# A change to a kernel

A Trainium2 kernel in raw Bass. Each change is traced through the code before it is run; then its result is given, and at the end why.

## The inputs

From the reference program:

~~~python
kernel_name = 'mk_dlrm_tower_d1_rec_r8_5889e6'
~~~

The reference program's inputs, by name, type and shape:

~~~text
dense_ctx: float32 [512, 16]
ids: int32 [512, 32]
tbl_0: float32 [1250, 64]
tbl_1: float32 [1250, 64]
tbl_2: float32 [12500, 64]
tbl_3: float32 [1250, 64]
tbl_4: float32 [12500, 64]
tbl_5: float32 [1250, 64]
tbl_6: float32 [12500, 64]
tbl_7: float32 [1250, 64]
tbl_8: float32 [1000, 64]
tbl_9: float32 [12500, 64]
tbl_10: float32 [125000, 64]
tbl_11: float32 [1250, 64]
tbl_12: float32 [1250, 64]
tbl_13: float32 [12500, 64]
tbl_14: float32 [12500, 64]
tbl_15: float32 [125000, 64]
tbl_16: float32 [1250, 64]
tbl_17: float32 [1000, 64]
tbl_18: float32 [1250, 64]
tbl_19: float32 [125000, 64]
tbl_20: float32 [1250, 64]
tbl_21: float32 [1000, 64]
tbl_22: float32 [1250, 64]
tbl_23: float32 [12500, 64]
tbl_24: float32 [1250, 64]
tbl_25: float32 [1250, 64]
tbl_26: float32 [1250, 64]
tbl_27: float32 [1250, 64]
tbl_28: float32 [1250, 64]
tbl_29: float32 [1250, 64]
tbl_30: float32 [1250, 64]
tbl_31: float32 [1250, 64]
W_top1: float32 [272, 512]
b_top1: float32 [512]
W_top2: float32 [512, 256]
b_top2: float32 [256]
W_top3: float32 [256, 1]
L0_rec_kernel: float32 [64, 496, 64]
L0_rec_W: float32 [256, 496]
L0_rec_b: float32 [256]
~~~

## The kernel

This version passes the check below.

~~~python
from contextlib import ExitStack
import concourse.bass as bass
from concourse import mybir
F32 = mybir.dt.float32
F32R = mybir.dt.float32r
U32 = mybir.dt.uint32
I32 = mybir.dt.int32
ALU = mybir.AluOpType
ACT = mybir.ActivationFunctionType
P = 128
BATCH = 512
FIELDS = 32
EMB = 64
D1 = 256
CTX = 16
H1, H2 = 512, 256
BT = BATCH // P
CHUNKS = FIELDS // 2
CHUNK_ORDER = list(range(CHUNKS))
FIELD = [2 * k + f for k in CHUNK_ORDER for f in range(2)]
ONE_HOT = (0, )
FIELDS_FIRST = [0, 1]
V_ROWS = 125
SPLITS_FIRST = 1
OH_RING = 4
TILES = [(c, i) for c in range(CHUNKS) for i in range(2 * c + 1)]
NT = len(TILES)
GROUPS = NT // 2
COLS = 4
SLOTS = 16
WIN = COLS * SLOTS
WINS = NT // WIN
KS = 8
SLICES = NT // KS
K_RAW = 3
K_RING = 8
POOL_FROM = 12
EARLY = 6
VECTOR_LEAD = 64
POOL_LEAD = 40
T_RING = 3
LEAD = 4
E_RING = 3
G_RING = 4
LATE = SLICES - 8
CTX_ROWS = 96
PROD_RING = 4
def pair_index(i, j):
    return i * FIELDS - i * (i + 1) // 2 + (j - i - 1)
GATHERED = [c for c in range(CHUNKS) if c not in ONE_HOT]
FIELDS_ORDER = FIELDS_FIRST + [c for c in range(CHUNKS) if c not in FIELDS_FIRST]
def last_group(c):
    return ((c + 1) ** 2 - 1) // 2
def plan():
    steps, slices, chunks = [], 0, 0
    for g in range(GROUPS):
        room = (2 * g - KS) // KS + K_RING
        while chunks < CHUNKS and (chunks < len(FIELDS_FIRST) or
                                   chunks * chunks - min(LEAD, max(0, 2 * chunks - 2)) <= 2 * g + 1):
            early = EARLY * (chunks - 1) // 2 if chunks >= len(FIELDS_FIRST) else SPLITS_FIRST if chunks else 0
            while slices < min(POOL_FROM, room, early):
                steps.append(("split", slices))
                slices += 1
            c = FIELDS_ORDER[chunks]
            steps.append(("one_hot" if c in ONE_HOT else "fields", c))
            chunks += 1
        while slices < SLICES and KS * slices <= 2 * g + 1 + KS:
            steps.append(("split", slices))
            slices += 1
        steps.append(("group", g))
        lead = VECTOR_LEAD if slices < POOL_FROM else POOL_LEAD
        if g % 4 == 3 and slices < min(SLICES, room, (2 * g + lead) // KS):
            steps.append(("split", slices))
            slices += 1
    return steps
def build(nc, ids, ids_t, iota, pick, tables, kern, w_pairs, b_int, ctx_rows, w_ctx_rows, w1, b1, w2, b2, w3, ident, selector, out):
    steps = plan()
    with ExitStack() as ctx:
        def sb(name, shape, dt=F32):
            return ctx.enter_context(nc.sbuf_tensor(name, shape, dt))
        def sem(name):
            return ctx.enter_context(nc.semaphore(name))
        ids_sb = sb("ids_sb", [P, BT, FIELDS], U32)
        gathered = sb("gathered", [P, G_RING, BT, 2 * EMB])
        table_raw = sb("table_raw", [V_ROWS, 2, 10 * EMB])
        table_split = sb("table_split", [V_ROWS, 2, 10, 2 * EMB], F32R)
        one_hot = sb("one_hot", [V_ROWS, OH_RING, BATCH], F32R)
        iota_sb = sb("iota_sb", list(iota.shape))
        pick_sb = sb("pick_sb", [P, 3 * EMB], F32R)
        x_split = sb("x_split", [P, FIELDS, BATCH], F32R)
        partner = sb("partner", [P, E_RING, BATCH])
        k_raw = sb("k_raw", [P, K_RAW, KS * P])
        k_hi = sb("k_hi", [P, K_RING, KS, P], F32R)
        k_lo = sb("k_lo", [P, K_RING, KS, P], F32R)
        prod = sb("prod", [P, PROD_RING, 2, BATCH])
        pair_sums = sb("pair_sums", [P, WINS, BATCH])
        ids_raw, ids_f = pair_sums[0:V_ROWS, 0:2].bitcast(I32), pair_sums[0:V_ROWS, 2:4]
        ident_sb = sb("ident_sb", [P, P])
        sel_sb = sb("sel_sb", [P, 2 * 32 - 2])
        w_pairs_raw = k_raw[:, 0, :].rearrange("p (w n) -> p w n", n=D1)
        ctx_split = sb("ctx_split", [CTX_ROWS, BATCH], F32R)
        w_ctx_split = sb("w_ctx_split", [CTX_ROWS, H1], F32R)
        w1_sb = gathered[:, 0:2].rearrange("p r t n -> p (r t n)").rearrange("p (k n) -> p k n", n=H1)
        w2_sb = gathered[:, 2:4].rearrange("p r t n -> p (r t n)").rearrange("p (k n) -> p k n", n=H2)
        w3_sb = sb("w3_sb", [P, H2 // P])
        b_int_sb = sb("b_int_sb", [P, D1 // P])
        b1_sb = sb("b1_sb", [P, H1 // P])
        b2_sb = sb("b2_sb", [P, H2 // P])
        h1_sb = prod[:, 0:2].rearrange("p a b n -> p (a b) n")
        h2_sb, y_sb = prod[:, 2], prod[0:1, 3, 0]
        pick_raw = prod[:, 2, 0, 0:3 * EMB]
        ctx_raw, w_ctx_raw = prod[0:CTX_ROWS, 3, 0], prod[0:CTX_ROWS, 3, 1]
        def late(s, n):
            return [k[:, s % K_RING].rearrange("p k m -> p (k m)").rearrange("p (a n) -> p a n", n=n)
                    for k in (k_hi, k_lo)]
        w1_hi, w1_lo = late(LATE, H1)
        wp_hi, wp_lo = late(LATE + 1, D1)
        sums_hi, sums_lo = zip(*(late(LATE + 2 + k, BATCH) for k in range(2)))
        z_hi, z_lo = late(LATE + 4, BATCH)
        t_ps = ctx.enter_context(nc.psum_tensor("t_ps", [P, T_RING, 2, BATCH], F32))
        tp_ps = ctx.enter_context(nc.psum_tensor("tp_ps", [P, BATCH], F32))
        sum_ps = ctx.enter_context(nc.psum_tensor("sum_ps", [P, BATCH], F32))
        ids_in = sem("ids_in")
        ident_in = sem("ident_in")
        top_in = sem("top_in")
        ctx_in = sem("ctx_in")
        pick_in = sem("pick_in")
        iota_in = sem("iota_in")
        pick_ready = sem("pick_ready")
        ctx_rounded = sem("ctx_rounded")
        ctx_ready = sem("ctx_ready")
        late_rounded = sem("late_rounded")
        late_ready = sem("late_ready")
        last_rounded = sem("last_rounded")
        last_ready = sem("last_ready")
        z_rounded = sem("z_rounded")
        late_in = sem("late_in")
        raw_in = [sem(f"raw_in{r}") for r in range(K_RAW)]
        rows_in = [sem(f"rows_in{r}") for r in range(G_RING)]
        k_rounded = sem("k_rounded")
        k_ready_v = sem("k_ready_v")
        k_ready_p = sem("k_ready_p")
        def wait_split(engine, s):
            if s < POOL_FROM:
                engine.wait_ge(k_ready_v, s + 1)
            else:
                engine.wait_ge(k_ready_p, s - POOL_FROM + 1)
        turned = sem("turned")
        table_in = [sem(f"table_in{k}") for k in range(2)]
        table_rounded = sem("table_rounded")
        table_ready = sem("table_ready")
        one_hot_ready = sem("one_hot_ready")
        one_hot_used = sem("one_hot_used")
        rows_picked = sem("rows_picked")
        x_kept = sem("x_kept")
        small, before = [], 0
        for c in [c for c in FIELDS_ORDER if c in ONE_HOT]:
            for f in range(2):
                per = tables[FIELD[2 * c + f]].shape[0] // V_ROWS
                small.append((FIELD[2 * c + f], per, 0 if per == 10 else 10, before))
                before += per
        def small_of(c, f):
            return 2 * [c for c in FIELDS_ORDER if c in ONE_HOT].index(c) + f
        def load_small(engine, k):
            field, per, _, _ = small[k]
            if k >= 2:
                engine.wait_ge(table_ready, k - 1)
            engine.dma_start(table_raw[:, k % 2, 0:per * EMB],
                             tables[field].rearrange("(p r) e -> p (r e)", r=per)).then_inc(table_in[k % 2], 16)
            engine.dma_start(ids_raw[:, k % 2, :], ids_t[field:field + 1, :].broadcast_to([V_ROWS, BATCH])
                             ).then_inc(table_in[k % 2], 16)
        def wait_bank(engine, c):
            k = FIELDS_ORDER.index(c)
            if k >= 1:
                last = FIELDS_ORDER[k - 1]
                if last in ONE_HOT:
                    engine.wait_ge(partner_ready, k)
                else:
                    engine.wait_ge(high_ready, 2 * GATHERED.index(last) + 2)
        def wait_x(engine, c):
            gathered_by = len([a for a in GATHERED if a <= c])
            picked_by = len([a for a in ONE_HOT if a <= c])
            if gathered_by:
                engine.wait_ge(low_ready, 2 * gathered_by)
            if picked_by:
                engine.wait_ge(x_kept, 2 * picked_by)
        high_ready = sem("high_ready")
        low_ready = sem("low_ready")
        partner_ready = sem("partner_ready")
        t_ready = sem("t_ready")
        prod_ready = sem("prod_ready")
        prod_used = sem("prod_used")
        window_kept = sem("window_kept")
        z_done = sem("z_done")
        z_kept = sem("z_kept")
        h1_done = sem("h1_done")
        h1_kept_a = sem("h1_kept_a")
        h1_kept_v = sem("h1_kept_v")
        h2_done = sem("h2_done")
        h2_kept_a = sem("h2_kept_a")
        h2_kept_v = sem("h2_kept_v")
        y_done = sem("y_done")
        y_kept = sem("y_kept")
        stored = sem("stored")
        block = ctx.enter_context(nc.Block())
        TOP = [
               (w3_sb[:], w3), (b_int_sb[:], b_int), (b1_sb[:], b1), (b2_sb[:], b2)]
        n_top = 16 * len(TOP)
        def late_splits():
            yield w1_hi, w1_lo, w1_sb
            yield wp_hi, wp_lo, w_pairs_raw
            yield sums_hi[0], sums_lo[0], pair_sums[:, 0:2]
            yield sums_hi[1][:, 0:1], sums_lo[1][:, 0:1], pair_sums[:, 2:3]
        @block.sync
        def _(sp):
            sp.dma_start(ids_sb[:], ids.bitcast(U32).rearrange("(t p) f -> p t f", p=P)).then_inc(ids_in, 16)
            def load_slice(s):
                if s >= K_RAW:
                    wait_split(sp, s - K_RAW)
                for half in range(2):
                    sp.dma_start(k_raw[half * EMB:(half + 1) * EMB, s % K_RAW, :],
                                 kern[:, s * KS * P:(s + 1) * KS * P]).then_inc(raw_in[s % K_RAW], 16)
            load_small(sp, 0)
            sp.dma_start(iota_sb[:], iota).then_inc(iota_in, 16)
            load_small(sp, 1)
            sp.dma_start(ident_sb[:], ident).then_inc(ident_in, 16)
            sp.dma_start(sel_sb[:], selector).then_inc(ident_in, 16)
            sp.dma_start(ctx_raw, ctx_rows).then_inc(ctx_in, 16)
            sp.dma_start(w_ctx_raw, w_ctx_rows).then_inc(ctx_in, 16)
            sp.dma_start(pick_raw, pick).then_inc(pick_in, 16)
            for s in range(SLICES):
                load_slice(s)
                if s == K_RING:
                    for dst, src in TOP:
                        sp.dma_start(dst, src).then_inc(top_in, 16)
            wait_split(sp, SLICES - 1)
            sp.dma_start(w_pairs_raw, w_pairs).then_inc(late_in, 16)
            sp.wait_ge(turned, len(GATHERED))
            sp.dma_start(w1_sb, w1[0:D1].rearrange("(k p) n -> p k n", p=P)).then_inc(late_in, 16)
            sp.dma_start(w2_sb, w2.rearrange("(k p) n -> p k n", p=P)).then_inc(late_in, 16)
            sp.wait_ge(y_kept, 1)
            sp.dma_start(out.rearrange("b a -> a b"), y_sb).then_inc(stored, 16)
            sp.wait_ge(stored, 16)
        @block.gpsimd
        def _(pool):
            pool.wait_ge(ids_in, 16)
            def gather(n):
                if n >= G_RING:
                    pool.wait_ge(turned, n - G_RING + 1)
                for f in range(2):
                    field = FIELD[2 * GATHERED[n] + f]
                    for t in range(BT):
                        pool.indirect_dma_start(
                            gathered[:, n % G_RING, t, f * EMB:(f + 1) * EMB], None, tables[field],
                            bass.IndirectOffsetOnAxis(ap=ids_sb[:, t, field:field + 1], axis=0),
                        ).then_inc(rows_in[n % G_RING], 16)
            for n in range(G_RING - 1):
                gather(n)
            for kind, n in steps:
                if kind == "fields" and GATHERED.index(n) + G_RING - 1 < len(GATHERED):
                    gather(GATHERED.index(n) + G_RING - 1)
                if kind == "split" and n >= POOL_FROM:
                    pool.wait_ge(k_rounded, n + 1)
                    hi = k_hi[:, n % K_RING].rearrange("p k m -> p (k m)")
                    lo = k_lo[:, n % K_RING].rearrange("p k m -> p (k m)")
                    pool.tensor_tensor(lo, k_raw[:, n % K_RAW, :], hi.bitcast(F32), ALU.subtract).then_inc(k_ready_p, 1)
            for n, (hi, lo, whole) in enumerate(late_splits()):
                pool.wait_ge(late_rounded, n + 1)
                pool.tensor_tensor(lo, whole, hi.bitcast(F32), ALU.subtract).then_inc(late_ready, 1)
        @block.tensor
        def _(pe):
            def turn(c):
                n = GATHERED.index(c)
                if n == 0:
                    pe.wait_ge(ident_in, 32)
                pe.wait_ge(rows_in[n % G_RING], 2 * BT * 16 * (n // G_RING + 1))
                wait_bank(pe, c)
                for t in range(BT):
                    mm = pe.transpose(tp_ps[:, t * P:(t + 1) * P], gathered[:, n % G_RING, t], ident_sb[:])
                mm.then_inc(turned, 1)
            def pick_rows(c):
                wait_bank(pe, c)
                for f in range(2):
                    k = small_of(c, f)
                    _, per, _, first = small[k]
                    pe.wait_ge(table_ready, k + 1)
                    if f == 1:
                        pe.wait_ge(x_kept, k)
                    for r in range(per):
                        pe.wait_ge(one_hot_ready, first + r + 1)
                        pe.matmul(tp_ps[:], table_split[:, k % 2, r, :], one_hot[:, (first + r) % OH_RING, :],
                                  start=(r == 0), stop=(r == per - 1)).then_inc(one_hot_used, 1)
                pe.wait_ge(x_kept, k + 1)
                if k == 1:
                    pe.wait_ge(pick_ready, 1)
                pe.matmul(tp_ps[:], pick_sb[:, EMB:3 * EMB], x_split[:, 2 * c, :], start=True, stop=False)
                pe.matmul(tp_ps[:], pick_sb[:, 0:2 * EMB], x_split[:, 2 * c + 1, :], start=False,
                          stop=True).then_inc(rows_picked, 1)
            def products(g):
                if g >= T_RING:
                    pe.wait_ge(prod_ready, g - T_RING + 1)
                for h in range(2):
                    t = 2 * g + h
                    c, i = TILES[t]
                    s, k = t // KS, t % KS
                    if t % KS == 0:
                        wait_split(pe, s)
                    if i == 0 or (i == 1 and h == 0):
                        wait_x(pe, c)
                    pe.matmul(t_ps[:, g % T_RING, h, :], k_hi[:, s % K_RING, k, :], x_split[:, i, :], start=True, stop=False)
                    mm = pe.matmul(t_ps[:, g % T_RING, h, :], k_lo[:, s % K_RING, k, :], x_split[:, i, :],
                                   start=False, stop=True)
                mm.then_inc(t_ready, 1)
            def reduce(q):
                w, k = q // SLOTS, q % SLOTS
                pe.wait_ge(prod_ready, 2 * q + 2)
                if k == 0 and w >= 1:
                    pe.wait_ge(window_kept, w)
                for j in range(COLS):
                    t = COLS * q + j
                    mm = pe.matmul(sum_ps[32 * j:32 * j + 32, :], sel_sb[:, 30 - 2 * k:62 - 2 * k],
                                   prod[:, (t // 2) % PROD_RING, t % 2, :], start=(k == 0), stop=(k == SLOTS - 1),
                                   tile_position=(0, 32 * j))
                mm.then_inc(prod_used, 1)
            for kind, n in steps:
                if kind == "fields":
                    turn(n)
                if kind == "one_hot":
                    pick_rows(n)
                if kind == "group":
                    products(n)
                    if n % 2 == 1 and n >= 3:
                        reduce((n - 3) // 2)
            def three(out, w_hi, w_lo, x_hi, x_lo, start, stop):
                pe.matmul(out, w_hi, x_hi, start=start, stop=False)
                pe.matmul(out, w_hi, x_lo, start=False, stop=False)
                return pe.matmul(out, w_lo, x_hi, start=False, stop=stop)
            z_ps = t_ps[:, (GROUPS - 3) % T_RING]
            def z_windows(windows):
                for m in range(D1 // P):
                    for w in windows:
                        cols = slice(m * P, (m + 1) * P)
                        mm = three(z_ps[:, m, :], wp_hi[:, w, cols], wp_lo[:, w, cols], sums_hi[w // 2][:, w % 2, :],
                                   sums_lo[w // 2][:, w % 2, :], start=(w == 0), stop=(w == WINS - 1))
                    if w == WINS - 1:
                        mm.then_inc(z_done, 1)
            pe.wait_ge(late_ready, 4)
            pe.wait_ge(prod_ready, GROUPS - 2)
            z_windows(range(WINS - 1))
            reduce(GROUPS // 2 - 1)
            h1_ps = [t_ps[:, g % T_RING, h, :] for g in (GROUPS - 2, GROUPS - 1) for h in range(2)]
            pe.wait_ge(ctx_ready, 2)
            for n in range(H1 // P):
                pe.matmul(h1_ps[n], w_ctx_split[:, n * P:(n + 1) * P], ctx_split[:], start=True, stop=False)
            pe.wait_ge(last_ready, 1)
            z_windows([WINS - 1])
            for n, m in [(0, 0), (1, 0), (0, 1), (1, 1), (2, 0), (2, 1), (3, 0), (3, 1)]:
                if n == 0:
                    pe.wait_ge(z_kept, m + 1)
                cols = slice(n * P, (n + 1) * P)
                mm = three(h1_ps[n], w1_hi[:, m, cols], w1_lo[:, m, cols], z_hi[:, m, :], z_lo[:, m, :],
                           start=False, stop=(m == 1))
                if m == 1:
                    mm.then_inc(h1_done, 1)
            h2_ps = [tp_ps[:], sum_ps[:]]
            for m in range(H1 // P):
                pe.wait_ge(h1_kept_a if m % 2 == 0 else h1_kept_v, m // 2 + 1)
                for n in range(H2 // P):
                    mm = pe.matmul(h2_ps[n], w2_sb[:, m, n * P:(n + 1) * P], h1_sb[:, m, :],
                                   start=(m == 0), stop=(m == H1 // P - 1))
                    if m == H1 // P - 1:
                        mm.then_inc(h2_done, 1)
            for m in range(H2 // P):
                pe.wait_ge(h2_kept_a if m == 0 else h2_kept_v, 1)
                mm = pe.matmul(z_ps[0:1, 0, :], w3_sb[:, m:m + 1], h2_sb[:, m, :], start=(m == 0),
                               stop=(m == H2 // P - 1))
            mm.then_inc(y_done, 1)
        @block.scalar
        def _(act):
            def keep_window(w):
                act.wait_ge(prod_used, SLOTS * (w + 1))
                act.copy(pair_sums[:, w, :], sum_ps[:]).then_inc(window_kept, 1)
            def round_small(k):
                _, per, _, _ = small[k]
                act.wait_ge(table_in[k % 2], 32 * (k // 2 + 1))
                act.copy(ids_f[:, k % 2, :], ids_raw[:, k % 2, :])
                act.copy(table_split[:, k % 2, 0:per, 0:EMB],
                         table_raw[:, k % 2, 0:per * EMB].rearrange("p (r e) -> p r e", e=EMB)
                         ).then_inc(table_rounded, 1)
            for k in range(min(2, len(small))):
                round_small(k)
            if len(small) > 2:
                load_small(act, 2)
            act.wait_ge(pick_in, 16)
            act.copy(pick_sb[:], pick_raw).then_inc(pick_ready, 1)
            act.wait_ge(ctx_in, 32)
            act.copy(ctx_split[:], ctx_raw).then_inc(ctx_rounded, 1)
            act.copy(w_ctx_split[:], w_ctx_raw).then_inc(ctx_rounded, 1)
            for kind, n in steps:
                if kind == "split":
                    act.wait_ge(raw_in[n % K_RAW], 32 * (n // K_RAW + 1))
                    if n >= K_RING:
                        act.wait_ge(t_ready, (n - K_RING + 1) * KS // 2)
                    act.copy(k_hi[:, n % K_RING].rearrange("p k m -> p (k m)"), k_raw[:, n % K_RAW, :]).then_inc(k_rounded, 1)
                if kind == "one_hot":
                    for f in range(2):
                        k = small_of(n, f)
                        act.wait_ge(one_hot_used, small[k][3] + small[k][1])
                        act.copy(x_split[:, 2 * n + f, :], tp_ps[:]).then_inc(x_kept, 1)
                        if k + 2 < len(small):
                            round_small(k + 2)
                            if k + 3 < len(small) and k + 3 >= 3:
                                load_small(act, k + 3)
                    act.wait_ge(rows_picked, small_of(n, 1) // 2 + 1)
                if kind == "fields":
                    act.wait_ge(turned, GATHERED.index(n) + 1)
                if kind in ("fields", "one_hot"):
                    if n >= E_RING:
                        act.wait_ge(prod_ready, last_group(n - E_RING) + 1)
                    act.copy(partner[:, n % E_RING, :], tp_ps[:]).then_inc(partner_ready, 1)
                if kind == "fields":
                    for f in range(2):
                        rows = slice(f * EMB, (f + 1) * EMB)
                        act.copy(x_split[rows, 2 * n + f, :], tp_ps[rows, :]).then_inc(high_ready, 1)
                if kind == "group" and n % 2 == 1 and n >= 3 and (n - 3) // 2 % SLOTS == SLOTS - 1 and n < GROUPS - 1:
                    keep_window((n - 3) // 2 // SLOTS)
                if kind == "group" and n == LATE * KS // 2 + 20:
                    act.wait_ge(late_in, 48)
                    act.wait_ge(top_in, n_top)
                    act.wait_ge(t_ready, (LATE + 5) * KS // 2)
                    for hi, _, whole in late_splits():
                        act.copy(hi, whole).then_inc(late_rounded, 1)
            act.wait_ge(prod_used, SLOTS * WINS)
            act.copy(sums_hi[1][:, 1, :], sum_ps[:]).then_inc(last_rounded, 1)
            for m in range(2):
                act.wait_ge(z_done, m + 1)
                act.activation(z_hi[:, m, :], t_ps[:, (GROUPS - 3) % T_RING, m, :], ACT.Identity,
                               bias=b_int_sb[:, m:m + 1]).then_inc(z_rounded, 1)
            for m in (0, 2):
                act.wait_ge(h1_done, m + 1)
                act.activation(h1_sb[:, m, :], t_ps[:, (GROUPS - 2 + m // 2) % T_RING, m % 2, :], ACT.Relu,
                               bias=b1_sb[:, m:m + 1]).then_inc(h1_kept_a, 1)
            act.wait_ge(h2_done, 1)
            act.activation(h2_sb[:, 0, :], tp_ps[:], ACT.Relu, bias=b2_sb[:, 0:1]).then_inc(h2_kept_a, 1)
            act.wait_ge(y_done, 1)
            act.copy(y_sb, t_ps[0:1, (GROUPS - 3) % T_RING, 0, :]).then_inc(y_kept, 1)
        @block.vector
        def _(dve):
            dve.wait_ge(iota_in, 16)
            for kind, n in steps:
                if kind == "split" and n < POOL_FROM:
                    dve.wait_ge(k_rounded, n + 1)
                    hi = k_hi[:, n % K_RING].rearrange("p k m -> p (k m)")
                    lo = k_lo[:, n % K_RING].rearrange("p k m -> p (k m)")
                    dve.tensor_tensor(lo, k_raw[:, n % K_RAW, :], hi.bitcast(F32), ALU.subtract).then_inc(k_ready_v, 1)
                if kind == "one_hot":
                    for f in range(2):
                        k = small_of(n, f)
                        _, per, column, first = small[k]
                        dve.wait_ge(table_rounded, k + 1)
                        dve.tensor_tensor(table_split[:, k % 2, 0:per, EMB:],
                                          table_raw[:, k % 2, 0:per * EMB].rearrange("p (r e) -> p r e", e=EMB),
                                          table_split[:, k % 2, 0:per, 0:EMB].bitcast(F32),
                                          ALU.subtract).then_inc(table_ready, 1)
                        for r in range(per):
                            if first + r >= OH_RING:
                                dve.wait_ge(one_hot_used, first + r - OH_RING + 1)
                            dve.tensor_scalar(one_hot[:, (first + r) % OH_RING, :], ids_f[:, k % 2, :],
                                              iota_sb[:, column + r:column + r + 1], None,
                                              ALU.is_equal).then_inc(one_hot_ready, 1)
                if kind == "fields":
                    for f in range(2):
                        dve.wait_ge(high_ready, 2 * GATHERED.index(n) + f + 1)
                        rows, other = slice(f * EMB, (f + 1) * EMB), slice((1 - f) * EMB, (2 - f) * EMB)
                        dve.tensor_tensor(x_split[other, 2 * n + f, :], partner[rows, n % E_RING, :],
                                          x_split[rows, 2 * n + f, :].bitcast(F32), ALU.subtract).then_inc(low_ready, 1)
                if kind == "group":
                    if n == 0:
                        for k, (parts, raw, row) in enumerate([(ctx_split, ctx_raw, 32), (w_ctx_split, w_ctx_raw, 64)]):
                            dve.wait_ge(ctx_rounded, k + 1)
                            low = parts[row:row + CTX, :]
                            dve.tensor_tensor(low, raw[row:row + CTX, :], low.bitcast(F32), ALU.subtract).then_inc(ctx_ready, 1)
                    c0, c1 = TILES[2 * n][0], TILES[2 * n + 1][0]
                    dve.wait_ge(t_ready, n + 1)
                    if n >= PROD_RING:
                        dve.wait_ge(prod_used, (n - PROD_RING) // 2 + 1)
                    dve.wait_ge(partner_ready, FIELDS_ORDER.index(c1) + 1)
                    a, b = c0 % E_RING, c1 % E_RING
                    q = partner[:, a:a + 1, :].broadcast_to([P, 2, BATCH])
                    if b == a + 1:
                        q = partner[:, a:b + 1, :]
                    if b < a:
                        q = partner[:, ::-(E_RING - 1), :]
                    dve.tensor_tensor(prod[:, n % PROD_RING], t_ps[:, n % T_RING], q, ALU.mult).then_inc(prod_ready, 1)
            dve.wait_ge(last_rounded, 1)
            dve.tensor_tensor(sums_lo[1][:, 1, :], sum_ps[:], sums_hi[1][:, 1, :].bitcast(F32),
                              ALU.subtract).then_inc(last_ready, 1)
            dve.wait_ge(top_in, n_top)
            for m in range(2):
                dve.wait_ge(z_rounded, m + 1)
                dve.scalar_tensor_tensor(out=z_lo[:, m, :], in0=t_ps[:, (GROUPS - 3) % T_RING, m, :],
                                         scalar=b_int_sb[:, m:m + 1], in1=z_hi[:, m, :].bitcast(F32), op0=ALU.add,
                                         op1=ALU.subtract).then_inc(z_kept, 1)
            for m in (1, 3):
                dve.wait_ge(h1_done, m + 1)
                dve.tensor_scalar(h1_sb[:, m, :], t_ps[:, (GROUPS - 2 + m // 2) % T_RING, m % 2, :], b1_sb[:, m:m + 1],
                                  0.0, ALU.add, ALU.max).then_inc(h1_kept_v, 1)
            dve.wait_ge(h2_done, 2)
            dve.tensor_scalar(h2_sb[:, 1, :], sum_ps[:], b2_sb[:, 1:2], 0.0, ALU.add, ALU.max).then_inc(h2_kept_v, 1)
def kernel(**inputs):
    import numpy as np
    import concourse.bacc as bacc
    from concourse.bass_utils import run_bass_kernel_spmd
    kern = np.asarray(inputs["L0_rec_kernel"])
    w = np.asarray(inputs["L0_rec_W"])
    kern_tiles = np.zeros((EMB, NT, 2, EMB), kern.dtype)
    w_pairs = np.zeros((P, WINS, D1), w.dtype)
    for t, (c, i) in enumerate(TILES):
        for h in range(2):
            j = 2 * c + h
            if i < j:
                a, b = FIELD[i], FIELD[j]
                pair = pair_index(min(a, b), max(a, b))
                kern_tiles[:, t, h, :] = kern[:, pair, :].T if a < b else kern[:, pair, :]
                q, k = t // COLS, t // COLS % SLOTS
                w_pairs[32 * (t % COLS) + 2 * k + h, q // SLOTS, :] = w[:, pair]
    def three_times(rows):
        out = np.zeros((CTX_ROWS, rows.shape[1]), rows.dtype)
        for k in range(3):
            out[32 * k:32 * k + CTX] = rows
        return out
    selector = np.zeros((P, 62), np.float32)
    selector[0:EMB, 30] = 1
    selector[EMB:P, 31] = 1
    row_numbers = [np.arange(V_ROWS)[:, None] * per + np.arange(per) for per in (10, 8)]
    pick = np.zeros((P, 3 * EMB), np.float32)
    pick[np.arange(P), EMB + np.arange(P) % EMB] = 1
    arrays = {
        "ids_t": np.asarray(inputs["ids"]).T,
        "iota": np.concatenate(row_numbers, axis=1).astype(np.float32),
        "pick": pick,
        "ids": np.asarray(inputs["ids"]),
        **{f"tbl_{f}": np.asarray(inputs[f"tbl_{f}"]) for f in range(FIELDS)},
        "kern": kern_tiles.reshape(EMB, NT * P),
        "w_pairs": w_pairs,
        "b_int": np.asarray(inputs["L0_rec_b"]).reshape(-1, P).T,
        "ctx_rows": three_times(np.asarray(inputs["dense_ctx"]).T),
        "w_ctx_rows": three_times(np.asarray(inputs["W_top1"])[D1:]),
        "w1": np.asarray(inputs["W_top1"]),
        "b1": np.asarray(inputs["b_top1"]).reshape(-1, P).T,
        "w2": np.asarray(inputs["W_top2"]),
        "b2": np.asarray(inputs["b_top2"]).reshape(-1, P).T,
        "w3": np.asarray(inputs["W_top3"]).reshape(-1, P).T,
        "ident": np.eye(P, dtype=np.float32),
        "selector": selector,
    }
    nc = bacc.Bacc("TRN2", target_bir_lowering=False, num_devices=1)
    arrays = {f"in_{name}": np.ascontiguousarray(a) for name, a in arrays.items()}
    aps = {name[3:]: nc.dram_tensor(name, a.shape, mybir.dt.from_np(a.dtype), kind="ExternalInput").ap()
           for name, a in arrays.items()}
    tables = [aps.pop(f"tbl_{f}") for f in range(FIELDS)]
    out = nc.dram_tensor("out_y", (BATCH, 1), F32, kind="ExternalOutput").ap()
    build(nc, tables=tables, out=out, **aps)
    return run_bass_kernel_spmd(nc, [arrays], core_ids=[0]).results[0]["out_y"]
~~~

## The check

Each version is built for the chip and then run in the instruction-level simulator with its race detector on. The run must end, and the outputs must be finite and agree with the reference within bounds. A version can fail by a data race, a semaphore race, a deadlock, NaN or inf, wrong values, a read of memory that it has not written, or a refusal by the build. The simulator fills memory that was never written with NaN and refuses most reads of bytes that still belong to an earlier tile. The race detector takes semaphore waits and drains, with what follows from them, as order. Queue order serves between TensorE's matmuls and transposes, except in the row-tile case below; on another engine it does not order a compute instruction's write after an earlier compute instruction's read, whatever the distance. It also counts as data races, when nothing orders them, two engines on one PSUM bank and 32-partition quadrant, reads included; two matmuls from different row tiles of one tiling mode into one bank and quadrant; and two Pool instructions in which different Q7 cores both read or both write the same 16 partitions, the cores being counted from each operand's start partition. A wait on an engine's compute instruction covers its earlier compute instructions. Most reads of SBUF or PSUM bytes last written under another tensor's name are refused, padding included.

## Change 1, to the kernel above

~~~diff
--- before.py
+++ after.py
@@ -35,8 +35,8 @@
 K_RAW = 3
 K_RING = 8
 POOL_FROM = 12
-EARLY = 6
-VECTOR_LEAD = 64
+EARLY = 4
+VECTOR_LEAD = 32
 POOL_LEAD = 40
 T_RING = 3
 LEAD = 4
@@ -107,7 +107,7 @@
         b1_sb = sb("b1_sb", [P, H1 // P])
         b2_sb = sb("b2_sb", [P, H2 // P])
         h1_sb = prod[:, 0:2].rearrange("p a b n -> p (a b) n")
-        h2_sb, y_sb = prod[:, 2], prod[0:1, 3, 0]
+        h2_sb, y_sb = prod[:, 2], prod[:, 3, 0, 0:BT]
         pick_raw = prod[:, 2, 0, 0:3 * EMB]
         ctx_raw, w_ctx_raw = prod[0:CTX_ROWS, 3, 0], prod[0:CTX_ROWS, 3, 1]
         def late(s, n):
@@ -117,6 +117,8 @@
         wp_hi, wp_lo = late(LATE + 1, D1)
         sums_hi, sums_lo = zip(*(late(LATE + 2 + k, BATCH) for k in range(2)))
         z_hi, z_lo = late(LATE + 4, BATCH)
+        w2_hi, w2_lo = late(LATE + 5, H2)
+        h1_hi, h1_lo = zip(*(late(LATE + 6 + k, BATCH) for k in range(2)))
         t_ps = ctx.enter_context(nc.psum_tensor("t_ps", [P, T_RING, 2, BATCH], F32))
         tp_ps = ctx.enter_context(nc.psum_tensor("tp_ps", [P, BATCH], F32))
         sum_ps = ctx.enter_context(nc.psum_tensor("sum_ps", [P, BATCH], F32))
@@ -196,6 +198,8 @@
         h1_done = sem("h1_done")
         h1_kept_a = sem("h1_kept_a")
         h1_kept_v = sem("h1_kept_v")
+        h1_rounded = sem("h1_rounded")
+        h1_ready = sem("h1_ready")
         h2_done = sem("h2_done")
         h2_kept_a = sem("h2_kept_a")
         h2_kept_v = sem("h2_kept_v")
@@ -211,6 +215,7 @@
             yield wp_hi, wp_lo, w_pairs_raw
             yield sums_hi[0], sums_lo[0], pair_sums[:, 0:2]
             yield sums_hi[1][:, 0:1], sums_lo[1][:, 0:1], pair_sums[:, 2:3]
+            yield w2_hi, w2_lo, w2_sb
         @block.sync
         def _(sp):
             sp.dma_start(ids_sb[:], ids.bitcast(U32).rearrange("(t p) f -> p t f", p=P)).then_inc(ids_in, 16)
@@ -239,7 +244,7 @@
             sp.dma_start(w1_sb, w1[0:D1].rearrange("(k p) n -> p k n", p=P)).then_inc(late_in, 16)
             sp.dma_start(w2_sb, w2.rearrange("(k p) n -> p k n", p=P)).then_inc(late_in, 16)
             sp.wait_ge(y_kept, 1)
-            sp.dma_start(out.rearrange("b a -> a b"), y_sb).then_inc(stored, 16)
+            sp.dma_start(out.rearrange("(p t) a -> p (t a)", t=BT), y_sb).then_inc(stored, 16)
             sp.wait_ge(stored, 16)
         @block.gpsimd
         def _(pool):
@@ -331,49 +336,70 @@
                     products(n)
                     if n % 2 == 1 and n >= 3:
                         reduce((n - 3) // 2)
-            def three(out, w_hi, w_lo, x_hi, x_lo, start, stop):
+            def with_high(out, w_hi, w_lo, x_hi, start):
                 pe.matmul(out, w_hi, x_hi, start=start, stop=False)
-                pe.matmul(out, w_hi, x_lo, start=False, stop=False)
-                return pe.matmul(out, w_lo, x_hi, start=False, stop=stop)
+                pe.matmul(out, w_lo, x_hi, start=False, stop=False)
             z_ps = t_ps[:, (GROUPS - 3) % T_RING]
-            def z_windows(windows):
+            def z_high(w):
                 for m in range(D1 // P):
-                    for w in windows:
-                        cols = slice(m * P, (m + 1) * P)
-                        mm = three(z_ps[:, m, :], wp_hi[:, w, cols], wp_lo[:, w, cols], sums_hi[w // 2][:, w % 2, :],
-                                   sums_lo[w // 2][:, w % 2, :], start=(w == 0), stop=(w == WINS - 1))
+                    cols = slice(m * P, (m + 1) * P)
+                    with_high(z_ps[:, m, :], wp_hi[:, w, cols], wp_lo[:, w, cols], sums_hi[w // 2][:, w % 2, :],
+                              start=(w == 0))
+            def z_low(w):
+                for m in range(D1 // P):
+                    mm = pe.matmul(z_ps[:, m, :], wp_hi[:, w, m * P:(m + 1) * P], sums_lo[w // 2][:, w % 2, :],
+                                   start=False, stop=(w == WINS - 1))
                     if w == WINS - 1:
                         mm.then_inc(z_done, 1)
             pe.wait_ge(late_ready, 4)
             pe.wait_ge(prod_ready, GROUPS - 2)
-            z_windows(range(WINS - 1))
+            for w in range(WINS - 1):
+                z_high(w)
+                z_low(w)
             reduce(GROUPS // 2 - 1)
             h1_ps = [t_ps[:, g % T_RING, h, :] for g in (GROUPS - 2, GROUPS - 1) for h in range(2)]
             pe.wait_ge(ctx_ready, 2)
             for n in range(H1 // P):
                 pe.matmul(h1_ps[n], w_ctx_split[:, n * P:(n + 1) * P], ctx_split[:], start=True, stop=False)
+            pe.wait_ge(last_rounded, 1)
+            z_high(WINS - 1)
             pe.wait_ge(last_ready, 1)
-            z_windows([WINS - 1])
-            for n, m in [(0, 0), (1, 0), (0, 1), (1, 1), (2, 0), (2, 1), (3, 0), (3, 1)]:
-                if n == 0:
-                    pe.wait_ge(z_kept, m + 1)
+            z_low(WINS - 1)
+            def h1_high(n, m):
                 cols = slice(n * P, (n + 1) * P)
-                mm = three(h1_ps[n], w1_hi[:, m, cols], w1_lo[:, m, cols], z_hi[:, m, :], z_lo[:, m, :],
-                           start=False, stop=(m == 1))
-                if m == 1:
-                    mm.then_inc(h1_done, 1)
+                with_high(h1_ps[n], w1_hi[:, m, cols], w1_lo[:, m, cols], z_hi[:, m, :], start=False)
+            def h1_low(n, m):
+                return pe.matmul(h1_ps[n], w1_hi[:, m, n * P:(n + 1) * P], z_lo[:, m, :], start=False, stop=(m == 1))
+            pe.wait_ge(z_rounded, 1)
+            for n in range(H1 // P):
+                h1_high(n, 0)
+            pe.wait_ge(z_kept, 1)
+            for n in range(H1 // P):
+                h1_low(n, 0)
+            for n in range(H1 // P):
+                pe.wait_ge(z_rounded, 2)
+                h1_high(n, 1)
+                pe.wait_ge(z_kept, 2)
+                h1_low(n, 1).then_inc(h1_done, 1)
             h2_ps = [tp_ps[:], sum_ps[:]]
+            pe.wait_ge(late_ready, 5)
             for m in range(H1 // P):
-                pe.wait_ge(h1_kept_a if m % 2 == 0 else h1_kept_v, m // 2 + 1)
+                pe.wait_ge(h1_rounded, m + 1)
                 for n in range(H2 // P):
-                    mm = pe.matmul(h2_ps[n], w2_sb[:, m, n * P:(n + 1) * P], h1_sb[:, m, :],
-                                   start=(m == 0), stop=(m == H1 // P - 1))
+                    cols = slice(n * P, (n + 1) * P)
+                    with_high(h2_ps[n], w2_hi[:, m, cols], w2_lo[:, m, cols], h1_hi[m // 2][:, m % 2, :], start=(m == 0))
+                pe.wait_ge(h1_ready, m + 1)
+                for n in range(H2 // P):
+                    mm = pe.matmul(h2_ps[n], w2_hi[:, m, n * P:(n + 1) * P], h1_lo[m // 2][:, m % 2, :],
+                                   start=False, stop=(m == H1 // P - 1))
                     if m == H1 // P - 1:
                         mm.then_inc(h2_done, 1)
-            for m in range(H2 // P):
-                pe.wait_ge(h2_kept_a if m == 0 else h2_kept_v, 1)
-                mm = pe.matmul(z_ps[0:1, 0, :], w3_sb[:, m:m + 1], h2_sb[:, m, :], start=(m == 0),
-                               stop=(m == H2 // P - 1))
+            pe.wait_ge(h2_kept_a, 1)
+            pe.wait_ge(h2_kept_v, 1)
+            for t in range(BT):
+                for m in range(H2 // P):
+                    mm = pe.matmul(z_ps[:, 0, t:t + 1], h2_sb[:, m, t::BT], w3_sb[:, m:m + 1], start=(m == 0),
+                                   stop=(m == H2 // P - 1))
             mm.then_inc(y_done, 1)
         @block.scalar
         def _(act):
@@ -428,8 +454,11 @@
                     act.wait_ge(late_in, 48)
                     act.wait_ge(top_in, n_top)
                     act.wait_ge(t_ready, (LATE + 5) * KS // 2)
-                    for hi, _, whole in late_splits():
+                    for hi, _, whole in list(late_splits())[:-1]:
                         act.copy(hi, whole).then_inc(late_rounded, 1)
+                if kind == "group" and n == (LATE + 6) * KS // 2 + 1:
+                    act.wait_ge(t_ready, (LATE + 6) * KS // 2)
+                    act.copy(w2_hi, w2_sb).then_inc(late_rounded, 1)
             act.wait_ge(prod_used, SLOTS * WINS)
             act.copy(sums_hi[1][:, 1, :], sum_ps[:]).then_inc(last_rounded, 1)
             for m in range(2):
@@ -440,10 +469,13 @@
                 act.wait_ge(h1_done, m + 1)
                 act.activation(h1_sb[:, m, :], t_ps[:, (GROUPS - 2 + m // 2) % T_RING, m % 2, :], ACT.Relu,
                                bias=b1_sb[:, m:m + 1]).then_inc(h1_kept_a, 1)
+                act.copy(h1_hi[m // 2][:, 0, :], h1_sb[:, m, :]).then_inc(h1_rounded, 1)
+                act.wait_ge(h1_kept_v, m // 2 + 1)
+                act.copy(h1_hi[m // 2][:, 1, :], h1_sb[:, m + 1, :]).then_inc(h1_rounded, 1)
             act.wait_ge(h2_done, 1)
             act.activation(h2_sb[:, 0, :], tp_ps[:], ACT.Relu, bias=b2_sb[:, 0:1]).then_inc(h2_kept_a, 1)
             act.wait_ge(y_done, 1)
-            act.copy(y_sb, t_ps[0:1, (GROUPS - 3) % T_RING, 0, :]).then_inc(y_kept, 1)
+            act.copy(y_sb, t_ps[:, (GROUPS - 3) % T_RING, 0, 0:BT]).then_inc(y_kept, 1)
         @block.vector
         def _(dve):
             dve.wait_ge(iota_in, 16)
@@ -505,6 +537,10 @@
                 dve.wait_ge(h1_done, m + 1)
                 dve.tensor_scalar(h1_sb[:, m, :], t_ps[:, (GROUPS - 2 + m // 2) % T_RING, m % 2, :], b1_sb[:, m:m + 1],
                                   0.0, ALU.add, ALU.max).then_inc(h1_kept_v, 1)
+                for k in (m - 1, m):
+                    dve.wait_ge(h1_rounded, k + 1)
+                    dve.tensor_tensor(h1_lo[k // 2][:, k % 2, :], h1_sb[:, k, :], h1_hi[k // 2][:, k % 2, :].bitcast(F32),
+                                      ALU.subtract).then_inc(h1_ready, 1)
             dve.wait_ge(h2_done, 2)
             dve.tensor_scalar(h2_sb[:, 1, :], sum_ps[:], b2_sb[:, 1:2], 0.0, ALU.add, ALU.max).then_inc(h2_kept_v, 1)
 def kernel(**inputs):
~~~

### Trace

1. The diff in order.
- `EARLY` 6→4 and `VECTOR_LEAD` 64→32: order of "split" steps in `plan()`.
- `y_sb` becomes `prod[:, 3, 0, 0:BT]`, [128,4].
- New `w2_hi/lo`, `h1_hi/lo` in k ring slots LATE+5..LATE+7.
- New semaphores `h1_rounded`, `h1_ready`.
- `late_splits` gains a fifth item, w2, which Pool also runs.
- Output DMA is `(p t) a -> p (t a)`.
- PE tail: high and low matmuls separated; h2 from split operands; y per t into `z_ps[:, 0, t:t+1]`.
- Scalar: first four late items, then `w2_hi` at a later group; h1 copies; new y copy.
- Vector: h1 low parts.

2. Constants. NT = sum(2c+1, c<16) = 256, GROUPS 128, SLICES 32, LATE 24. Ring slots: LATE→0, 25→1, 26,27→2,3, 28→4, 29→5, 30→6, 31→7. Slots are 8×128 = 1024 floats. `w1_hi` (2,512), `wp` (4,256), `sums` (2,512), `w2_hi` (4,256), `h1_hi` (2,512) each: all fit. The rings are F32R, so matmul operands match `x_split`'s kind.

3. Plan order. Can a split be emitted after a group that needs it? `while slices < SLICES and KS * slices <= 2 * g + 1 + KS` forces slice floor((2g+9)/8) before group g, independent of the lead. Group g needs slice 2g//8, so always one ahead. Does the forced split deadlock on the ring? Scalar for slice n waits `t_ready >= (n-7)*4`. A forced slice n appears when 8n ≤ 2g+9, g ≥ 4n-4; groups before number about 4n-4, above 4n-28. `early` is bounded by `room`, which gives n < (2g-8)//8+8, so 4(n-7) ≤ g: only earlier groups are needed. Early now is 4*(chunks-1)//2: for chunks=2, 2; SPLITS_FIRST 1 for chunk 1. Chunk scheduling is unaffected by slices.

4. Is there any cross-engine cycle from a new plan order? Pool, PE, Scalar and Vector walk the same steps. Scalar at a split also needs `raw_in`, whose load waits split s-3, done by Vector or Pool at earlier steps. Vector split s needs only `k_rounded`. Pool's gather waits `turned` for earlier chunks. First trip: g=0, chunks 0 (one-hot), slices <min(12,7,1): chunk 1 is preceded by split 0. `room` at g=0 is (-8)//8+8=7, early ≤7. Lower leads only remove earliness; each wait points to an earlier step, so no cycle.

5. Late splits position. Group n == 24*4+20 = 116 on Scalar: `t_ready >= 116`, groups 0..115. Before that step all slices must have been split on Scalar: does POOL_LEAD 40 with room, or the forced loop, finish slice 31 by then? Forced: 8*31=248 ≤ 2g+9 → g=120. Lead: room = (2g-8)//8+8; at g=115 (g%4==3) room = 27+8=35, limit (230+40)//8=33→32. At g=91: (182+40)//8=27, room 29. One per four groups; g=95: limit 28; g=111: limit (222+40)//8=32. POOL_LEAD is unchanged, but VECTOR_LEAD governs slices below 12; can the backlog reach the end? The limit is g-lead based, rising exactly one per four groups. After slice 12 the lead limit jumps by one: at g=4j+3, limit = (8j+6+40)//8 = j+5. With lead 32, limit is (8j+38)//8 = j+4. So under VECTOR_LEAD slices reach j+4 unless early already gives more, since forced floors are lower but one per four groups lets lag persist. Does lag persist?

6. Lag test. At 4j+3, at most one split is added, so a deficit relative to the limit persists unless early or forced adds. Early for chunk index c is 4*(c-1)//2 = 2(c-1), emitted when c²-4 ≤ 2g+1. Chunks 0,1: 0 then 1. c=2 (g=0, 4-2=2≤1 false; g=1): early 2. c=3: 9-4=5, g=2: early 4. c=4: 12 ≤ 2g+1, g=6: early 6, room (12-8)//8+8=8. At g=3 (j=0): limit 4, slices 4: none. At g=6: 6. c=5: 21, g=10: early 8. c=6: 32, g=16: 10. c=7: 45, g=22: 12. At g=23 (j=5) slices 12, POOL limit j+5=10, none. Later: j=8 (g=35) limit 13 → 13; then one each: slices = j+5. j=27 (g=111): 32. So slice 31 is split just after group 111, before group 116, as the passing plan's limit also gives. No lag.

7. `late_in` and slot reuse. SP waits split 31, then loads w_pairs into `k_raw[:,0]`; slices 30 and 27 used slot 0; `wait_split(31)` follows Pool's in-order tensor_tensors. Scalar at group 116 waits `late_in` 48; Pool reached split 31 earlier. Deadlock? `turned` 15 earlier. Fine. Slots 0..4 hold slices 24..28; `t_ready >= 116` covers slices through 28 (groups 112..115). First four items use slots 0..3.

8. `w2_hi` uses slot 5 = slice 29, groups 116..119. Scalar at group n == 30*4+1 = 121 waits `t_ready >= 120`: groups 0..119 complete. Who else accesses slot 5? Pool wrote `k_lo` slice 29; PE waits on it, so t_ready implies it. Scalar's own write of hi slice 29 precedes through Pool and PE. `w2_lo` by Pool waits `late_rounded >= 5`, after that. `w2_sb` is DMA'd into gathered slots 2,3 after `turned` 15, with `late_in` 48 observed by Scalar; Pool observes through Scalar's increment. Can w2's step wait block Vector? Scalar at 121 needs PE's groups 0..119, needing prod_ready and `window_kept`. keep_window 2 sits at (n-3)//2=47, n=97, before. Good.

9. Does pair_sums[:,2:3] exist at 116? w=2 is kept at group 97. Unchanged.

10. h1 slots 6,7: slices 30,31, groups 120..127. Scalar writes `h1_hi` after `h1_done`, PE having finished those matmuls in order, so reads are complete: a wait on PE's increment covers its earlier ones. Vector writes `h1_lo` after `h1_rounded`, transitively after h1_done. Pool's `k_lo` writes there precede PE's reads. Good. `sums_hi[1][:,1]` unchanged.

11. PE tail waits. `z_high(3)` needs `last_rounded` (sums_hi[1][:,1]); wp by `late_ready` 4. PSUM bank: `sum_ps` read by Vector for sums_lo after Scalar's read, PE writes z bank meanwhile: different. z_ps group: m=0 and m=1 are separate banks, start at w=0, interleaved across banks only. `z_low(3)` m=0 increments z_done, and PE proceeds to m=1's bank while Scalar reads bank 0. No conflict. z_done 2 similarly.
`h1_high(n,0)` after z_rounded 1 reads only `z_hi[:,0]`; it writes h1_ps banks while Vector reads z_ps bank 0. Different banks. h1_ps banks: groups 126,127 → slots 0,1; z_ps group 125 → slot 2. Vector's prod reads of 126,127 were covered by `reduce(63)` waiting prod_ready 128. Then z_kept 2, `h1_low(n,1)` increments h1_done n=0..3, whereupon Scalar reads bank 0 while PE goes on in n=1.

12. h2 into tp_ps and sum_ps: sum_ps last read by Vector, `last_ready` awaited. tp_ps last read by Scalar's high_ready copies and partner copy, before x waits. `start=(m==0)` on each first matmul, later False. h2_done: n=0 increments then n=1 writes sum_ps; Scalar waits 1 and reads tp_ps only.

13. Deadlock in the h1 exchange. Scalar m=0: h1_done 1, activation, copy h1_hi[0][0] (rounded 1), waits h1_kept_v 1. Vector m=1: h1_done 2, writes, kept_v; then k=0 waits rounded 1, k=1 waits 2. Scalar continues to m=2. No cycle. Scalar's copy reads its own preceding activation output with no wait: `act.copy(h1_hi..., h1_sb[:, m, :])` directly after. Is that a race? The Trainium skill's Vector engine page says AWS's compiler treats same-engine read-after-write as needing a semaphore, and its measured list includes a ScalarE accumulator. The stated check orders same-engine write-then-read how? "On another engine it does not order a write after an earlier read" names only that direction. Existing `round_small` has copies of distinct data; the Vector one-hot reads other engines' output. New Vector k=m reads `h1_sb[:, m]` its own write, but waits rounded m+1, which Scalar issued after kept_v, so that is ordered. Scalar's is not: does the passing code hold a comparable case? Scalar copy `h1_hi` reads h1_sb on the same queue; in the passing code, `late_splits` on Scalar reads `pair_sums[:, 0:2]`, written by Scalar's own `act.copy(pair_sums[:, w, :], ...)`; ordering there can come through later t_ready waits: window_kept awaited by PE. So no equivalent there. The partner copy and x_split copy read PSUM, not own output.

14. More on that suspicion. The check takes "semaphore waits and drains, with what follows from them, as order"; queue order is said to serve between TensorE instructions. The exclusion for other engines names a write after an earlier read. The wording "takes semaphore waits and drains" makes a read right after an own write doubtful; the Trainium skill's PSUM page calls the ScalarE queue strict FIFO, which is issue order only. A bacc build is used; whether it inserts a drain is not shown. This remains an open risk.

15. WAR on own engines: h1_sb is in `prod[:,0:2]`, whose last reader is PE reduce, covered by h1_done. h2_sb `prod[:,2]` likewise. y_sb in `prod[:,3]`: PE's reads are earlier, y_done covers. Scalar writes all 128 partitions; DMA reads after y_kept.

16. y matmul: lhsT `h2_sb[:, m, t::4]` is [128,128], rhs `w3_sb[:, m:m+1]`, both F32. Output z_ps[:,0,t], [128,1]; row p is batch 4p+t, matching `(p t)`. Groups per t run sequentially in one bank: start of t clears bits, but earlier columns are finished and keep data. z_ps bank 0's last Vector read, z_kept, was awaited. `b_int`/top waits persist; w3 is covered by Scalar's top_in through late_ready. The output DMA has 16-byte runs, legal.

17. Weighing. Schedule, ring slots, banks and layout close. The riskiest new access is Scalar's `act.copy(h1_hi[m // 2][:, 0, :], h1_sb[:, m, :])` directly after the activation writing `h1_sb[:, m, :]`; `.then_inc(h1_kept_a, 1)` has no waiter left, since PE's wait on it was removed. No semaphore wait or drain stands between the pair on Scalar. By the stated rule of order this is met on every schedule; a data race is the forecast, with a pass possible if queue order is credited to a read after an own write.

Verdict before the run: it fails with a data race (chance of passing: 42 in 100).

### Result

The version failed with a data race.

~~~text
RaceCondition: Single-core race (core 0)
READ(prod) without proper synchronization with prior op WRITE(prod) which is Activation instruction #99, but this READ is only synchronized with Activation instructions through #98.
Prior Instruction I-2083 : ACT Activation wait:S[h1_done]>=1 out=[dt.float32@prod_set:[[4096, 128], [1, 512]]] in=[dt.float32@t_ps_set:[[3072, 128], [1, 512]], dt.float32@b1_sb_set:[[4, 128], [1, 1]], 1, 0] func=ActivationFunctionType.Relu  update:S[h1_kept_a]++1
Current Instruction I-2084 : ACT TensorCopy out=[dt.float32r@k_hi_set+6144:[[8192, 128], [1, 512]]] in=[dt.float32@prod_set:[[4096, 128], [1, 512]]]  update:S[h1_rounded]++1
~~~

## Trying a fix

Step 13 finds it, and step 17 forecasts it. I-2083 is the m=0 activation writing `h1_sb`, Activation instruction #99. I-2084 is `act.copy(h1_hi[m // 2][:, 0, :], ...)` reading it, ordered only through #98. Scalar must wait for `h1_kept_a` between each pair, for m=2 too.

~~~diff
--- before.py
+++ after.py
@@ -470,4 +470,5 @@
                 act.activation(h1_sb[:, m, :], t_ps[:, (GROUPS - 2 + m // 2) % T_RING, m % 2, :], ACT.Relu,
                                bias=b1_sb[:, m:m + 1]).then_inc(h1_kept_a, 1)
+                act.wait_ge(h1_kept_a, m // 2 + 1)
                 act.copy(h1_hi[m // 2][:, 0, :], h1_sb[:, m, :]).then_inc(h1_rounded, 1)
                 act.wait_ge(h1_kept_v, m // 2 + 1)
~~~

`h1_kept_a` reaches 1 and 2 when the m=0 and m=2 activations complete, so each copy now follows its own write. Scalar waits only for an increment it has already issued, so no deadlock arises. Vector's reads follow `h1_rounded`, whose second count follows Scalar's wait for `h1_kept_v`. What remains is a fault hidden later, in the split second layer, the strided output matmuls or the new output layout; the banks and counts there close. Chance of passing: 90 in 100.

The patched version passed the check.

The run confirms that the missing wait was the fault and that nothing behind it fails the check; the patched version was not run on a chip. The patch cures the fault: the wait stands between each write and its read, for m=2 as well, though no run tested that half alone. It gives up only the chance for the copy to start before its activation completes, and keeps the whole change. The code shows no other place to mend.

## Why change 1 failed

Between compute instructions of one engine, the check takes waits and drains, with what follows from them, as order and credits queue order only between TensorE's matmuls and transposes, except in the row-tile case, so on Scalar a read does not follow its own engine's write by queue order. Before the change Scalar never read `h1_sb` back: PE was its reader, behind its waits on `h1_kept_a` and `h1_kept_v`. Vector's `h1_lo` read of its own write is ordered through Scalar, by `h1_kept_v` and then `h1_rounded`.

Chip harm is unclear (not run). The Trainium skill's Vector engine page says AWS's compiler wants a semaphore for same-engine read-after-write, and measured stale reads of Vector tile tails and of a ScalarE accumulator used as scale. Neither is this case, a ScalarE copy of a full 512-column row right behind its writer.

The trace in hindsight. Steps 13 and 17 decided it and hold. Step 13 also found the right contrast: `late_splits` reads Scalar's own `pair_sums`, but PE waits on `window_kept` and Scalar then waits on `t_ready`. Step 14 left open whether queue order counts for a read after an own write, and whether the build inserts a drain. The message settles both for this pair: it does not count, and no ordering drain was there. The doubt about queue order was resolvable from the check's text. The patched version's pass bears out the steps that closed the schedule, ring slots, banks and output layout.

To carry over. When a change makes an instruction on an engine other than TensorE read what an earlier instruction of the same engine wrote, look for a wait or drain between them, directly or through another engine; an increment that nobody awaits orders nothing.
